# A change to a kernel

A Trainium2 kernel in Tile. Each change is traced through the code before it is run; then its result is given, and at the end why.

## The inputs

From the reference program:

~~~python
kernel_name = 'mk_conv_preact_d2_conv_nhwc768_6fa7ff'
def setup_inputs(seed: int = 0):
    np.random.seed(seed)
    _w = jnp.asarray
    def _rec_inputs():
        import jax
        import jax.numpy as jnp
        _gk = jax.random.key(seed)
        x = -0.0005963 + 1.001 * jax.random.normal(jax.random.fold_in(_gk, 1), (4, 32, 32, 768), jnp.float32)
        return x
    x = _rec_inputs()
    def _L0_conv_setup():
        import jax, jax.numpy as jnp
        import numpy as np
        NUM_HEADS = 12
        def _get_rel_pos(size: int, rel_pos: jnp.ndarray) -> jnp.ndarray:
            coords = jnp.arange(size)[:, None] - jnp.arange(size)[None, :] + (size - 1)
            return rel_pos[coords]
        key = jax.random.key(seed)
        ks = jax.random.split(key, 6)
        C = 768
        hd = C // NUM_HEADS
        H = W = 32
        x = jax.random.normal(ks[0], (4, H, W, C), dtype=jnp.float32)
        Wqkv = jax.random.normal(ks[1], (C, 3 * C), dtype=jnp.float32) * 0.02
        Wproj = jax.random.normal(ks[2], (C, C), dtype=jnp.float32) * 0.02
        bproj = jax.random.normal(ks[3], (C,), dtype=jnp.float32) * 0.02
        rel_pos_h = jax.random.normal(ks[4], (2 * H - 1, hd), dtype=jnp.float32) * 0.02
        rel_pos_w = jax.random.normal(ks[5], (2 * W - 1, hd), dtype=jnp.float32) * 0.02
        return {'x': x, 'Wqkv': Wqkv, 'Wproj': Wproj, 'bproj': bproj, 'rel_pos_h': rel_pos_h, 'rel_pos_w': rel_pos_w}
    _L0_conv_all = _L0_conv_setup()
    _L0_conv_in = {k: v for k, v in _L0_conv_all.items() if k in ('Wqkv', 'Wproj', 'bproj', 'rel_pos_h', 'rel_pos_w', )}
    del _L0_conv_all
    def _L1_conv_setup():
        import jax, jax.numpy as jnp
        import numpy as np
        NUM_HEADS = 12
        def _rel_index(size):
            return jnp.arange(size)[:, None] - jnp.arange(size)[None, :] + (size - 1)
        key = jax.random.key(seed)
        ks = jax.random.split(key, 7)
        B, H, W, C = (192, 14, 14, 768)
        d = C // NUM_HEADS
        L = 2 * 14 - 1
        return {'x': jax.random.normal(ks[0], (B, H, W, C), dtype=jnp.float32), 'qkv_w': jax.random.normal(ks[1], (3 * C, C), dtype=jnp.float32) * 0.02, 'qkv_b': jax.random.normal(ks[2], (3 * C,), dtype=jnp.float32) * 0.02, 'proj_w': jax.random.normal(ks[3], (C, C), dtype=jnp.float32) * 0.02, 'proj_b': jax.random.normal(ks[4], (C,), dtype=jnp.float32) * 0.02, 'rel_pos_h': jax.random.normal(ks[5], (L, d), dtype=jnp.float32) * 0.02, 'rel_pos_w': jax.random.normal(ks[6], (L, d), dtype=jnp.float32) * 0.02}
    _L1_conv_all = _L1_conv_setup()
    _L1_conv_in = {k: v for k, v in _L1_conv_all.items() if k in ('qkv_w', 'qkv_b', 'proj_w', 'proj_b', 'rel_pos_h', 'rel_pos_w', )}
    del _L1_conv_all
    return {
        "x": x,
        "L0_conv_Wqkv": _L0_conv_in["Wqkv"],
        "L0_conv_Wproj": _L0_conv_in["Wproj"],
        "L0_conv_bproj": _L0_conv_in["bproj"],
        "L0_conv_rel_pos_h": _L0_conv_in["rel_pos_h"],
        "L0_conv_rel_pos_w": _L0_conv_in["rel_pos_w"],
        "L1_conv_qkv_w": _L1_conv_in["qkv_w"],
        "L1_conv_qkv_b": _L1_conv_in["qkv_b"],
        "L1_conv_proj_w": _L1_conv_in["proj_w"],
        "L1_conv_proj_b": _L1_conv_in["proj_b"],
        "L1_conv_rel_pos_h": _L1_conv_in["rel_pos_h"],
        "L1_conv_rel_pos_w": _L1_conv_in["rel_pos_w"],
    }
~~~

## The kernel

This version passes the check below.

~~~python
from contextlib import ExitStack
import concourse.bass as bass
import concourse.tile as tile
from concourse import mybir
from concourse._compat import with_exitstack
from concourse.masks import make_identity
FP = mybir.dt.float32
AF = mybir.ActivationFunctionType
ALU = mybir.AluOpType
ENGINES = {getattr(mybir.EngineType, e) for e in ("PE", "DVE", "Activation", "Pool", "SP")}
P = 128
B, HW, C = 4, 32, 768
S = HW * HW
NH, D = 12, 64
NC = C // P
NT = S // P
NG, GS = 32, C // 32
EPS = 1e-5
SCALE = D ** -0.5
HALF = 512
LAYERS = 2
NP = NH // 2
FULL = 2 * HW - 1
BIG = 3.0e38
@with_exitstack
def attention_blocks(ctx: ExitStack, tc: tile.TileContext, a: dict, out: bass.AP):
    nc = tc.nc
    PSUM = bass.MemoryType.PSUM
    const = ctx.enter_context(tc.tile_pool(name="const", bufs=1))
    wpool = ctx.enter_context(tc.tile_pool(name="weights", bufs=3))
    wopool = ctx.enter_context(tc.tile_pool(name="wo", bufs=2))
    xpool = ctx.enter_context(tc.tile_pool(name="x", bufs=6))
    apool = ctx.enter_context(tc.tile_pool(name="attn", bufs=6))
    qkpool = ctx.enter_context(tc.tile_pool(name="qk", bufs=2))
    vpool = ctx.enter_context(tc.tile_pool(name="v", bufs=2))
    scpool = ctx.enter_context(tc.tile_pool(name="sc", bufs=6))
    tmppool = ctx.enter_context(tc.tile_pool(name="tmp", bufs=2))
    tbpool = ctx.enter_context(tc.tile_pool(name="tb", bufs=4))
    ptpool = ctx.enter_context(tc.tile_pool(name="pt", bufs=2))
    relpool = ctx.enter_context(tc.tile_pool(name="rel", bufs=2))
    xspool = ctx.enter_context(tc.tile_pool(name="xs", bufs=1))
    iopool = ctx.enter_context(tc.tile_pool(name="io", bufs=4))
    small = ctx.enter_context(tc.tile_pool(name="small", bufs=4))
    dram = ctx.enter_context(tc.tile_pool(name="scratch", bufs=1, space=bass.MemoryType.DRAM))
    dram2 = ctx.enter_context(tc.tile_pool(name="scratch2", bufs=2, space=bass.MemoryType.DRAM))
    ps_s = ctx.enter_context(tc.tile_pool(name="ps_s", bufs=2, space=PSUM))
    ps_m = ctx.enter_context(tc.tile_pool(name="ps_m", bufs=2, space=PSUM))
    mid = [dram.tile([C, S], FP, tag=f"mid{b}", name=f"mid{b}") for b in range(B)]
    srcs = [[a["x"][b] for b in range(B)], mid]
    dsts = [mid, [out[b] for b in range(B)]]
    images = [(l, b) for l in range(LAYERS) for b in range(B)]
    NI = len(images)
    NPAIR = NI * NP
    xn_of, w_of, wo_of = {}, {}, {}
    def load_x(im):
        l, b = images[im]
        xn_of[im] = [xpool.tile([P, S], FP, tag="xn", name=f"xn_{im}_{c}") for c in range(NC)]
        for c in range(NC):
            nc.sync.dma_start(out=xn_of[im][c], in_=srcs[l][b][c * P : (c + 1) * P, :])
    def load_w(g, which):
        im, pair = divmod(g, NP)
        src = a[f"wqkv{images[im][0]}"][pair].rearrange("k p (c o) -> k p c o", c=NC)
        w = wpool.tile([P, NC, P], FP, tag="w", name=f"w_{g}_{which}")
        w_of[g, which] = w
        nc.sync.dma_start(out=w, in_=src[which])
    load_x(0)
    for which in range(3):
        load_w(0, which)
    ident = const.tile([P, P], FP, tag="ident", name="ident")
    make_identity(nc, ident)
    grp = const.tile([P, NC, NG], FP, tag="grp", name="grp")
    nc.gpsimd.memset(grp, 1.0 / GS)
    grpT = const.tile([NG, C], FP, tag="grpT", name="grpT")
    nc.gpsimd.memset(grpT, 1.0)
    for sign, base in ((1, 0), (-1, GS - 1)):
        nc.gpsimd.affine_select(
            out=grp, in_=grp, compare_op=ALU.is_ge, fill=0.0, base=base,
            pattern=[[sign * P, NC], [-sign * GS, NG]], channel_multiplier=sign,
        )
        nc.gpsimd.affine_select(
            out=grpT, in_=grpT, compare_op=ALU.is_ge, fill=0.0, base=base,
            pattern=[[sign, C]], channel_multiplier=-sign * GS,
        )
    tabs = []
    for l in range(LAYERS):
        tab = const.tile([P, 2, 2 * HW], FP, tag=f"tab{l}", name=f"tab{l}")
        nc.gpsimd.memset(tab, 0.0)
        for i, ax in enumerate("hw"):
            src = a[f"rel{ax}{l}"]
            n = src.shape[1]
            nc.sync.dma_start(out=tab[:, i, FULL - n : FULL], in_=src)
            if n < FULL:
                nc.gpsimd.tensor_copy(
                    tab[:, i, : FULL - n],
                    tab[:, i, FULL - n : FULL - n + 1].to_broadcast([P, FULL - n]),
                )
        nc.gpsimd.tensor_scalar(tab, tab, 1.0 / SCALE, None, ALU.mult)
        tabs.append(tab.rearrange("p a r -> p (a r)"))
    bo = []
    for l in range(LAYERS):
        t = const.tile([P, NC], FP, tag=f"bo{l}", name=f"bo{l}")
        nc.sync.dma_start(out=t, in_=a[f"bo{l}"])
        bo.append(t)
    bqkv = const.tile([P, 3, NP], FP, tag="bqkv", name="bqkv")
    nc.sync.dma_start(out=bqkv, in_=a["bqkv1"].rearrange("p (k n) -> p k n", k=3))
    mv_of = {
        im: const.tile([P, NC, 2], FP, tag=f"mv{im}", name=f"mv_{im}") for im in range(NI)
    }
    half_stats = {}
    def stats(im, c, i, x):
        if i == 0:
            half_stats[im] = small.tile([P, 2, 6], FP, tag="st", name=f"st_{im}_{c}")
        st = half_stats[im]
        nc.vector.bn_stats(st[:, i, :], x)
        if i == 1:
            nc.vector.bn_aggr(mv_of[im][:, c, :], st.rearrange("p i s -> p (i s)"))
    def load_stats(im, c, i):
        l, b = images[im]
        x = xspool.tile([P, HALF], FP, tag="xs", name=f"xs_{im}_{c}_{i}")
        nc.sync.dma_start(out=x, in_=srcs[l][b][c * P : (c + 1) * P, i * HALF : (i + 1) * HALF])
        later.append(lambda: stats(im, c, i, x))
    def group_mean(cols, name):
        t = ps_m.tile([P, S], FP, tag="m", name=f"gm_{name}")
        for c in range(NC):
            nc.tensor.matmul(
                t[0:NG, 0:1], lhsT=grp[:, c, :], rhs=cols(c), start=(c == 0), stop=(c == NC - 1)
            )
        return t[0:NG, 0:1]
    def to_channels(g, name):
        t = ps_m.tile([P, S], FP, tag="m", name=f"gb_{name}")
        for c in range(NC):
            nc.tensor.matmul(
                t[:, c : c + 1], lhsT=grpT[:, c * P : (c + 1) * P], rhs=g, start=True, stop=True
            )
        return t[:, 0:NC]
    def norm(im):
        mv, n = mv_of[im], f"{im}"
        g = small.tile([NG, 4], FP, tag="g", name=f"g_{n}")
        mean = small.tile([P, NC], FP, tag="mean", name=f"mean_{n}")
        rstd = small.tile([P, NC], FP, tag="rstd", name=f"rstd_{n}")
        var = small.tile([P, NC], FP, tag="var", name=f"var_{n}")
        def means():
            nc.vector.tensor_copy(g[:, 0:1], group_mean(lambda c: mv[:, c, 0:1], f"mean_{n}"))
        def variances():
            nc.vector.tensor_copy(mean, to_channels(g[:, 0:1], f"mean_{n}"))
            nc.vector.tensor_tensor(var, mv[:, :, 0], mean, ALU.subtract)
            nc.vector.tensor_tensor(var, var, var, ALU.mult)
            nc.vector.tensor_tensor(var, var, mv[:, :, 1], ALU.add)
        def deviations():
            nc.vector.tensor_scalar(
                g[:, 1:2], group_mean(lambda c: var[:, c : c + 1], f"var_{n}"), EPS, None, ALU.add
            )
            nc.scalar.activation(g[:, 2:3], g[:, 1:2], AF.Sqrt)
            nc.vector.reciprocal(g[:, 3:4], g[:, 2:3])
        def spread():
            nc.vector.tensor_copy(rstd, to_channels(g[:, 3:4], f"rstd_{n}"))
        def apply(c):
            nc.vector.tensor_scalar(
                xn_of[im][c], xn_of[im][c], mean[:, c : c + 1], rstd[:, c : c + 1],
                ALU.subtract, ALU.mult,
            )
        return [means, variances, deviations, spread], apply
    qkv_of, v_of, rel_of, t_of = {}, {}, {}, {}
    def project_in(g, which, i):
        im, pair = divmod(g, NP)
        l = images[im][0]
        xn, w = xn_of[im], w_of[g, which]
        cols = slice(i * HALF, (i + 1) * HALF)
        if i == 0:
            pool, tag = (tmppool, "tmp") if which == 2 else (qkpool, "qk"[which])
            qkv_of[g, which] = pool.tile([P, S], FP, tag=tag, name=f"{'qkv'[which]}_{g}")
        to = qkv_of[g, which][:, cols]
        if which == 2:
            to = qkv_of[g, 2].rearrange("p (k j y) -> p y k j", y=4, k=NT)[:, 2 * i : 2 * i + 2]
        t = ps_m.tile([P, 2, HALF], FP, tag="m", name=f"pj_{g}_{which}_{i}")
        for c in range(NC):
            for a in range(2):
                rows = slice(a * D, (a + 1) * D)
                nc.tensor.matmul(
                    t[:, a, :], lhsT=w[rows, c, :], rhs=xn[c][rows, cols],
                    start=(c == 0), stop=(c == NC - 1),
                )
            if c < NC - 1:
                yield True
        t = [t[:, a, :] for a in range(2)]
        if which == 2:
            t = [x.rearrange("p (y k j) -> p y k j", y=2, k=NT) for x in t]
        if l == 0:
            nc.scalar.copy(to, t[0])
        else:
            nc.scalar.activation(to, t[0], AF.Identity, bias=bqkv[:, which, pair : pair + 1])
        nc.vector.tensor_tensor(to, t[1], to, ALU.add)
        if which == 0:
            (later if pair else early).append(lambda: positions(g, i))
        if which == 2 and i == 1:
            late.append(lambda: turn_values(g))
        if i == 1 and g + 1 < NPAIR:
            later.append(lambda: load_w(g + 1, which))
        if which == 2 and i == 1 and pair == NP - 1 and im + 1 < NI:
            early.append(lambda: load_x(im + 1))
        yield True
    def turn_values(g):
        v_of[g] = vpool.tile([P, NT, P], FP, tag="v", name=f"v_{g}")
        t = ps_m.tile([P, NT, P], FP, tag="m", name=f"vt_{g}")
        for k in range(NT):
            nc.tensor.transpose(t[:, k, :], qkv_of[g, 2][:, k * P : (k + 1) * P], ident)
        nc.scalar.copy(v_of[g], t)
    def positions(g, i):
        l = images[g // NP][0]
        q = qkv_of[g, 0]
        if i == 0:
            t_of[g] = dram2.tile([S, 2 * P], FP, tag="tdr", name=f"tdr_{g}")
            rel_of[g] = relpool.tile([P, 2, 2, NT, HW], FP, tag="rel", name=f"rel_{g}")
        ps = ps_m.tile([P, 2, 4, P], FP, tag="m", name=f"tp_{g}_{i}")
        for j in range(4):
            for h in range(2):
                rows = slice(h * D, (h + 1) * D)
                at = 4 * i + j
                nc.tensor.matmul(
                    ps[:, h, j, :], lhsT=q[rows, at * P : (at + 1) * P], rhs=tabs[l][rows, :],
                    start=True, stop=True,
                )
        t = tmppool.tile([P, 4, 2, P], FP, tag="tmp", name=f"t_{g}_{i}")
        nc.scalar.copy(t, ps.rearrange("p h j r -> p j h r"))
        td = t_of[g]
        nc.scalar.dma_start(
            out=td[i * HALF : (i + 1) * HALF, :].rearrange("(j p) r -> p j r", p=P),
            in_=t.rearrange("p j h r -> p j (h r)"),
        )
        if i == 1:
            later.append(lambda: diagonals(g))
    def diagonals(g):
        td = t_of[g]
        for h in range(2):
            for ax in range(2):
                for y in range(4):
                    at = HW * y * 2 * P + h * P + HW - 1 + 2 * HW * ax - (y if ax == 0 else 0)
                    src = bass.AP(
                        td.tensor, td.offset + at,
                        [[2 * P - ax, HW], [P * 2 * P - (4 if ax == 0 else 0), NT], [1, HW]],
                    )
                    nc.sync.dma_start(out=rel_of[g][32 * y : 32 * y + 32, h, ax, :, :], in_=src)
    sc_of, st_of, tb_of, pt_of, attn_of = {}, {}, {}, {}, {}
    def biases(g, n):
        rel = rel_of[g]
        for h in range(2):
            sc = scpool.tile([P, HW, HW], FP, tag="sc", name=f"sc_{g}_{n}_{h}")
            sc_of[g, n, h] = sc
            nc.gpsimd.tensor_tensor(
                sc, rel[:, h, 0, n, :].unsqueeze(2).to_broadcast([P, HW, HW]),
                rel[:, h, 1, n, :].unsqueeze(1).to_broadcast([P, HW, HW]), ALU.add,
            )
    def scores(g, n):
        q, k = qkv_of[g, 0], qkv_of[g, 1]
        ps = [ps_s.tile([P, S], FP, tag="s", name=f"s_{g}_{n}_{h}") for h in range(2)]
        for i in range(2):
            cols = slice(i * HALF, (i + 1) * HALF)
            for h in range(2):
                rows = slice(h * D, (h + 1) * D)
                nc.tensor.matmul(
                    ps[h][:, cols], lhsT=q[rows, n * P : (n + 1) * P], rhs=k[rows, cols],
                    start=True, stop=True,
                )
        scale = SCALE if g // NP < B else SCALE * SCALE
        st = small.tile([P, 3, 2], FP, tag="sm", name=f"sm_{g}_{n}")
        st_of[g, n] = st
        for h in range(2):
            sc = sc_of[g, n, h].rearrange("p y x -> p (y x)")
            nc.vector.tensor_tensor_reduce(
                out=sc, in0=ps[h], in1=sc, scale=-scale, scalar=BIG, op0=ALU.add, op1=ALU.min,
                accum_out=st[:, 0, h : h + 1],
            )
            nc.scalar.activation(
                sc, sc, AF.Exp, bias=st[:, 0, h : h + 1], scale=-1.0,
                accum_out=st[:, 1, h : h + 1],
            )
    def divide(g, n):
        st = st_of[g, n]
        nc.vector.reciprocal(st[:, 2, :], st[:, 1, :])
        for h in range(2):
            sc = sc_of[g, n, h].rearrange("p y x -> p (y x)")
            nc.gpsimd.tensor_scalar(sc, sc, st[:, 2, h : h + 1], 1.0, ALU.mult, ALU.mult)
    def turn(g, n):
        quarter, j = divmod(n, 2)
        for h in range(2):
            if j == 0:
                tb_of[h] = tbpool.tile([P, HW, 2, HW], FP, tag="tb", name=f"tb_{g}_{n}_{h}")
            tb = tb_of[h]
            nc.vector.transpose(tb[:, :, j, :], sc_of[g, n, h])
            if j == 1:
                td = dram2.tile([P, S * 2], FP, tag=f"td{h}", name=f"td_{g}_{n}_{h}")
                nc.sync.dma_start(out=td, in_=tb.rearrange("p k n i -> p (k n i)"))
                behind.append(lambda h=h, td=td: read_back(g, quarter, h, td))
    def read_back(g, quarter, h, td):
        pt = ptpool.tile([P, 4, NT, 2 * HW], FP, tag=f"pt{h}", name=f"pt_{g}_{quarter}_{h}")
        pt_of[g, quarter, h] = pt
        nc.sync.dma_start(
            out=pt.rearrange("p r k t -> p r (k t)"),
            in_=td.rearrange("(r j) (y t) -> (j y) r t", r=4, y=4),
        )
    def weigh(g, quarter):
        if quarter == 0:
            attn_of[g] = apool.tile([P, S], FP, tag="attn", name=f"attn_{g}")
        av = ps_m.tile([P, S], FP, tag="m", name=f"av_{g}_{quarter}")[:, : 2 * P]
        for k in range(NT):
            for h in range(2):
                rows = slice(h * D, (h + 1) * D)
                nc.tensor.matmul(
                    av[rows, :], lhsT=v_of[g][:, k, rows], rhs=pt_of[g, quarter, h][:, :, k, :],
                    start=(k == 0), stop=(k == NT - 1),
                )
        at = quarter * 2 * P
        nc.vector.tensor_copy(
            attn_of[g][:, at : at + 2 * P].rearrange("p (n r i) -> p r n i", n=2, r=4),
            av.rearrange("p (r n i) -> p r n i", n=2, r=4),
        )
    parts = [(im, p, o, i) for im in range(NI) for p in range(2) for o in range(NC) for i in range(2)]
    place = {part: at for at, part in enumerate(parts)}
    part_of, res_of = {}, {}
    fetched = 0
    def chunks(im, p):
        cut = NC // 2 if im + 1 < NI else NC - 1
        return (0, cut) if p == 0 else (cut, NC)
    def fetch(upto):
        nonlocal fetched
        while fetched <= min(upto, len(parts) - 1):
            im, p, o, i = parts[fetched]
            l, b = images[im]
            c0, c1 = chunks(im, p)
            if (p, o, i) == (0, 0, 0):
                part_of[im] = dram2.tile([C, S], FP, tag="part", name=f"part_{im}")
            if i == 0:
                w = wopool.tile([P, NC - 1, P], FP, tag="wo", name=f"wo_{im}_{p}_{o}")
                wo_of[im, p, o] = w
                nc.sync.dma_start(
                    out=w[:, : c1 - c0, :],
                    in_=a[f"wo{l}"][o][:, c0 * P : c1 * P].rearrange("p (c o) -> p c o", o=P),
                )
            res = iopool.tile([P, HALF], FP, tag="res", name=f"res_{im}_{p}_{o}_{i}")
            res_of[im, p, o, i] = res
            src = srcs[l][b] if p == 0 else part_of[im]
            nc.sync.dma_start(out=res, in_=src[o * P : (o + 1) * P, i * HALF : (i + 1) * HALF])
            fetched += 1
    def project_out(im, p, o, i):
        l, b = images[im]
        rows = slice(o * P, (o + 1) * P)
        cols = slice(i * HALF, (i + 1) * HALF)
        if im + 1 == NI:
            fetch(place[im, p, o, i] + 3)
        c0, c1 = chunks(im, p)
        w, res = wo_of[im, p, o], res_of[im, p, o, i]
        t = ps_m.tile([P, S], FP, tag="m", name=f"o_{im}_{p}_{o}_{i}")[:, :HALF]
        for c in range(c0, c1):
            nc.tensor.matmul(
                t, lhsT=w[:, c - c0, :], rhs=attn_of[im * NP + c][:, cols],
                start=(c == c0), stop=(c == c1 - 1),
            )
            if c < c1 - 1:
                yield True
        if p == 0:
            nc.vector.scalar_tensor_tensor(res, t, bo[l][:, o : o + 1], res, ALU.add, ALU.add)
        else:
            nc.vector.tensor_tensor(res, t, res, ALU.add)
        if p == 1 and l + 1 < LAYERS:
            stats(im + B, o, i, res)
        dst = part_of[im] if p == 0 else dsts[l][b]
        if im + 1 == NI:
            nc.sync.dma_start(out=dst[rows, cols], in_=res)
        else:
            early.append(lambda: nc.sync.dma_start(out=dst[rows, cols], in_=res))
            if i == 1:
                early.append(lambda: fetch(place[im, p, o, i] + 4))
        yield True
    early, later, late, behind = [], [], [], []
    def run(todo):
        while todo:
            todo.pop(0)()
    def prepare(g):
        return [(project_in(g, which, i), NC) for which in range(3) for i in range(2)]
    def put_out(im, p, groups):
        c0, c1 = chunks(im, p)
        return [(project_out(im, p, at // 2, at % 2), c1 - c0) for at in groups]
    def staged(f):
        f()
        return
        yield
    def left(groups):
        return sum(n for _, n in groups)
    def take(groups, n):
        while groups and n > 0:
            group, count = groups[0]
            if next(group, None) is None:
                groups.pop(0)
            else:
                groups[0] = (group, count - 1)
                n -= 1
        while groups and groups[0][1] == 0:
            for _ in groups.pop(0)[0]:
                pass
    with tc.manual_schedule(engines=ENGINES):
        for c in range(NC):
            for i in range(2):
                stats(0, c, i, xn_of[0][c][:, i * HALF : (i + 1) * HALF])
        stages, apply = norm(0)
        for stage in stages:
            stage()
        for c in range(NC):
            apply(c)
        todo = prepare(0)
        while todo:
            take(todo, 1)
            run(early)
        run(later)
        run(late)
        fetch(3)
        biases(0, 0)
        scores(0, 0)
        divide(0, 0)
        biases(0, 1)
        units = [(g, n) for g in range(NPAIR) for n in range(NT)]
        for at, (g, n) in enumerate(units):
            im, pair = divmod(g, NP)
            end = im + 1 == NI
            if n == 0:
                ins = prepare(g + 1) if g + 1 < NPAIR else []
                if pair < 3:
                    todo = ins + (put_out(im - 1, 1, range(4 * pair, 4 * pair + 4)) if im else [])
                elif pair < NP - 1:
                    todo = ins + ([] if end else put_out(im, 0, range(4 * pair - 12, 4 * pair - 8)))
                    if pair == NP - 2 and not end:
                        stages, apply = norm(im + 1)
                        for at_group, stage in enumerate(stages):
                            todo.insert(2 * at_group + 1, (staged(stage), 0))
                elif not end:
                    todo = put_out(im, 0, range(8, 12)) + ins
            if pair < 4 and im + 1 < B and n % 2 == 0 and n < 6:
                load_stats(im + 1, *divmod(3 * pair + n // 2, 2))
            if end and pair == NP - 1 and n == 3:
                todo = put_out(im, 0, range(12))
            run(early)
            early, later = later, early
            if at + 2 < len(units):
                biases(*units[at + 2])
            if at + 1 < len(units):
                scores(*units[at + 1])
            ready = late[:1]
            del late[:1]
            ready_reads = list(behind)
            behind.clear()
            turn(g, n)
            run(ready_reads)
            if at + 1 < len(units):
                divide(*units[at + 1])
            if not end and (pair, n) in ((NP - 2, 7), (NP - 1, 0), (NP - 1, 1)):
                for c in range(2):
                    apply(2 * ((n + 1) % NT) + c)
            take(todo, -(-left(todo) // (NT - n)))
            if n % 2 == 0 and at > 3:
                weigh(units[at - 4][0], units[at - 4][1] // 2)
            run(ready)
        weigh(NPAIR - 1, 2)
        run(early)
        run(later)
        run(behind)
        weigh(NPAIR - 1, 3)
        todo = put_out(NI - 1, 1, range(12))
        while todo:
            take(todo, 1)
            run(early)
def kernel(
    x, L0_conv_Wqkv, L0_conv_Wproj, L0_conv_bproj, L0_conv_rel_pos_h, L0_conv_rel_pos_w,
    L1_conv_qkv_w, L1_conv_qkv_b, L1_conv_proj_w, L1_conv_proj_b, L1_conv_rel_pos_h,
    L1_conv_rel_pos_w,
):
    import concourse.bacc as bacc
    import numpy as np
    from concourse.bass_utils import run_bass_kernel_spmd
    def by_pair(w):
        return w.reshape(NC, P, 3, NP, P).transpose(3, 2, 1, 0, 4).reshape(NP, 3, P, NC * P)
    def by_output(w):
        return w.reshape(NC, P, NC, P).transpose(2, 1, 0, 3).reshape(NC, P, NC * P)
    def table(r):
        r = np.asarray(r)[::-1].T
        return np.concatenate([r, r], axis=0)
    arrays = {
        "x": np.asarray(x).reshape(B, S, C).transpose(0, 2, 1),
        "wqkv0": by_pair(np.asarray(L0_conv_Wqkv)),
        "wqkv1": by_pair(np.asarray(L1_conv_qkv_w).T),
        "wo0": by_output(np.asarray(L0_conv_Wproj)),
        "wo1": by_output(np.asarray(L1_conv_proj_w).T),
        "bqkv1": np.asarray(L1_conv_qkv_b).reshape(3 * NP, P).T,
        "bo0": np.asarray(L0_conv_bproj).reshape(NC, P).T,
        "bo1": np.asarray(L1_conv_proj_b).reshape(NC, P).T,
        "relh0": table(L0_conv_rel_pos_h),
        "relw0": table(L0_conv_rel_pos_w),
        "relh1": table(L1_conv_rel_pos_h),
        "relw1": table(L1_conv_rel_pos_w),
    }
    arrays = {n: np.ascontiguousarray(v) for n, v in arrays.items()}
    nc = bacc.Bacc("TRN2", target_bir_lowering=False, num_devices=1)
    aps = {n: nc.dram_tensor(f"in_{n}", v.shape, FP, kind="ExternalInput").ap() for n, v in arrays.items()}
    out = nc.dram_tensor("out", (B, C, S), FP, kind="ExternalOutput").ap()
    with tile.TileContext(nc) as tc:
        attention_blocks(tc, aps, out)
    r = run_bass_kernel_spmd(nc, [{f"in_{n}": v for n, v in arrays.items()}], core_ids=[0])
    got = r.results[0]["out"]
    return np.ascontiguousarray(got.transpose(0, 2, 1)).reshape(B, HW, HW, C)
~~~

## The check

Each version is built for the chip and then run in the instruction-level simulator with its race detector on. The run must end, and the outputs must be finite and agree with the reference within bounds. A version can fail by a data race, a semaphore race, a deadlock, NaN or inf, wrong values, a read of memory that it has not written, or a refusal by the build. The simulator fills memory that was never written with NaN and refuses most reads of bytes that still belong to an earlier tile. Tile gives a tile its slot at its first write; tiles of one tag take their slots in the order in which the code first writes them, while other ready work may be reordered; a deadlock over slots is found when the kernel is built. The race detector takes semaphore waits and drains, with what follows from them, as order. Queue order serves between TensorE's matmuls and transposes, except in the row-tile case below; on another engine it does not order a compute instruction's write after an earlier compute instruction's read, whatever the distance. It also counts as data races, when nothing orders them, two engines on one PSUM bank and 32-partition quadrant, reads included; two matmuls from different row tiles of one tiling mode into one bank and quadrant; and two Pool instructions in which different Q7 cores both read or both write the same 16 partitions, the cores being counted from each operand's start partition. A wait on an engine's compute instruction covers its earlier compute instructions. Most reads of SBUF or PSUM bytes last written under another tensor's name are refused, padding included.

## Change 1, to the kernel above

~~~diff
--- before.py
+++ after.py
@@ -28,7 +28,7 @@
     PSUM = bass.MemoryType.PSUM
     const = ctx.enter_context(tc.tile_pool(name="const", bufs=1))
     wpool = ctx.enter_context(tc.tile_pool(name="weights", bufs=3))
-    wopool = ctx.enter_context(tc.tile_pool(name="wo", bufs=2))
+    wopool = ctx.enter_context(tc.tile_pool(name="wo", bufs=3))
     xpool = ctx.enter_context(tc.tile_pool(name="x", bufs=6))
     apool = ctx.enter_context(tc.tile_pool(name="attn", bufs=6))
     qkpool = ctx.enter_context(tc.tile_pool(name="qk", bufs=2))
@@ -70,7 +70,7 @@
     make_identity(nc, ident)
     grp = const.tile([P, NC, NG], FP, tag="grp", name="grp")
     nc.gpsimd.memset(grp, 1.0 / GS)
-    grpT = const.tile([NG, C], FP, tag="grpT", name="grpT")
+    grpT = const.tile([P, C], FP, tag="grpT", name="grpT")
     nc.gpsimd.memset(grpT, 1.0)
     for sign, base in ((1, 0), (-1, GS - 1)):
         nc.gpsimd.affine_select(
@@ -135,12 +135,13 @@
         return t[:, 0:NC]
     def norm(im):
         mv, n = mv_of[im], f"{im}"
-        g = small.tile([NG, 4], FP, tag="g", name=f"g_{n}")
+        g = small.tile([P, 4], FP, tag="g", name=f"g_{n}")
         mean = small.tile([P, NC], FP, tag="mean", name=f"mean_{n}")
         rstd = small.tile([P, NC], FP, tag="rstd", name=f"rstd_{n}")
         var = small.tile([P, NC], FP, tag="var", name=f"var_{n}")
         def means():
-            nc.vector.tensor_copy(g[:, 0:1], group_mean(lambda c: mv[:, c, 0:1], f"mean_{n}"))
+            nc.gpsimd.memset(g, 0.0)
+            nc.vector.tensor_copy(g[0:NG, 0:1], group_mean(lambda c: mv[:, c, 0:1], f"mean_{n}"))
         def variances():
             nc.vector.tensor_copy(mean, to_channels(g[:, 0:1], f"mean_{n}"))
             nc.vector.tensor_tensor(var, mv[:, :, 0], mean, ALU.subtract)
@@ -148,10 +149,10 @@
             nc.vector.tensor_tensor(var, var, mv[:, :, 1], ALU.add)
         def deviations():
             nc.vector.tensor_scalar(
-                g[:, 1:2], group_mean(lambda c: var[:, c : c + 1], f"var_{n}"), EPS, None, ALU.add
-            )
-            nc.scalar.activation(g[:, 2:3], g[:, 1:2], AF.Sqrt)
-            nc.vector.reciprocal(g[:, 3:4], g[:, 2:3])
+                g[0:NG, 1:2], group_mean(lambda c: var[:, c : c + 1], f"var_{n}"), EPS, None, ALU.add
+            )
+            nc.scalar.activation(g[0:NG, 2:3], g[0:NG, 1:2], AF.Sqrt)
+            nc.vector.reciprocal(g[0:NG, 3:4], g[0:NG, 2:3])
         def spread():
             nc.vector.tensor_copy(rstd, to_channels(g[:, 3:4], f"rstd_{n}"))
         def apply(c):
@@ -191,7 +192,7 @@
             nc.scalar.activation(to, t[0], AF.Identity, bias=bqkv[:, which, pair : pair + 1])
         nc.vector.tensor_tensor(to, t[1], to, ALU.add)
         if which == 0:
-            (later if pair else early).append(lambda: positions(g, i))
+            (later if pair else mid).append(lambda: positions(g, i))
         if which == 2 and i == 1:
             late.append(lambda: turn_values(g))
         if i == 1 and g + 1 < NPAIR:
@@ -290,11 +291,11 @@
             if j == 1:
                 td = dram2.tile([P, S * 2], FP, tag=f"td{h}", name=f"td_{g}_{n}_{h}")
                 nc.sync.dma_start(out=td, in_=tb.rearrange("p k n i -> p (k n i)"))
-                behind.append(lambda h=h, td=td: read_back(g, quarter, h, td))
-    def read_back(g, quarter, h, td):
+                behind.append(lambda queue=None, h=h, td=td: read_back(g, quarter, h, td, queue))
+    def read_back(g, quarter, h, td, queue=None):
         pt = ptpool.tile([P, 4, NT, 2 * HW], FP, tag=f"pt{h}", name=f"pt_{g}_{quarter}_{h}")
         pt_of[g, quarter, h] = pt
-        nc.sync.dma_start(
+        (queue or nc.sync).dma_start(
             out=pt.rearrange("p r k t -> p r (k t)"),
             in_=td.rearrange("(r j) (y t) -> (j y) r t", r=4, y=4),
         )
@@ -314,78 +315,87 @@
             attn_of[g][:, at : at + 2 * P].rearrange("p (n r i) -> p r n i", n=2, r=4),
             av.rearrange("p (r n i) -> p r n i", n=2, r=4),
         )
+    def cuts(im):
+        return [0, NC // 2, NC] if im + 1 < NI else [0, NC // 2, NC - 1, NC]
     parts = [(im, p, o, i) for im in range(NI) for p in range(2) for o in range(NC) for i in range(2)]
     place = {part: at for at, part in enumerate(parts)}
-    part_of, res_of = {}, {}
-    fetched = 0
-    def chunks(im, p):
-        cut = NC // 2 if im + 1 < NI else NC - 1
-        return (0, cut) if p == 0 else (cut, NC)
+    part_of, res_of, sum_of = {}, {}, {}
+    fetched = [0, 0]
     def fetch(upto):
-        nonlocal fetched
-        while fetched <= min(upto, len(parts) - 1):
-            im, p, o, i = parts[fetched]
+        while fetched[0] <= min(upto + 2, len(parts) - 1):
+            im, p, o, i = parts[fetched[0]]
+            c0, c1 = cuts(im)[p : p + 2]
+            if i == 0:
+                w = wopool.tile([P, NC // 2, P], FP, tag="wo", name=f"wo_{im}_{p}_{o}")
+                nc.sync.dma_start(
+                    out=w[:, : c1 - c0, :],
+                    in_=a[f"wo{images[im][0]}"][o][:, c0 * P : c1 * P].rearrange(
+                        "p (c o) -> p c o", o=P
+                    ),
+                )
+                for c in range(c0, c1):
+                    wo_of[im, o, c] = w[:, c - c0, :]
+            fetched[0] += 1
+        while fetched[1] <= min(upto, len(parts) - 1):
+            im, p, o, i = parts[fetched[1]]
             l, b = images[im]
-            c0, c1 = chunks(im, p)
             if (p, o, i) == (0, 0, 0):
                 part_of[im] = dram2.tile([C, S], FP, tag="part", name=f"part_{im}")
-            if i == 0:
-                w = wopool.tile([P, NC - 1, P], FP, tag="wo", name=f"wo_{im}_{p}_{o}")
-                wo_of[im, p, o] = w
-                nc.sync.dma_start(
-                    out=w[:, : c1 - c0, :],
-                    in_=a[f"wo{l}"][o][:, c0 * P : c1 * P].rearrange("p (c o) -> p c o", o=P),
-                )
             res = iopool.tile([P, HALF], FP, tag="res", name=f"res_{im}_{p}_{o}_{i}")
             res_of[im, p, o, i] = res
             src = srcs[l][b] if p == 0 else part_of[im]
             nc.sync.dma_start(out=res, in_=src[o * P : (o + 1) * P, i * HALF : (i + 1) * HALF])
-            fetched += 1
+            fetched[1] += 1
+    def fetch_last():
+        im = NI - 1
+        w = wpool.tile([P, NC, P], FP, tag="w", name="w_last")
+        src = a[f"wo{images[im][0]}"].rearrange("o p (c k) -> c p o k", c=NC)
+        nc.sync.dma_start(out=w, in_=src[NC - 1])
+        for o in range(NC):
+            wo_of[im, o, NC - 1] = w[:, o, :]
+            sum_of[o] = xpool.tile([P, S], FP, tag="xn", name=f"sum_{o}")
     def project_out(im, p, o, i):
         l, b = images[im]
         rows = slice(o * P, (o + 1) * P)
         cols = slice(i * HALF, (i + 1) * HALF)
-        if im + 1 == NI:
-            fetch(place[im, p, o, i] + 3)
-        c0, c1 = chunks(im, p)
-        w, res = wo_of[im, p, o], res_of[im, p, o, i]
+        c0, c1 = cuts(im)[p : p + 2]
         t = ps_m.tile([P, S], FP, tag="m", name=f"o_{im}_{p}_{o}_{i}")[:, :HALF]
         for c in range(c0, c1):
             nc.tensor.matmul(
-                t, lhsT=w[:, c - c0, :], rhs=attn_of[im * NP + c][:, cols],
+                t, lhsT=wo_of[im, o, c], rhs=attn_of[im * NP + c][:, cols],
                 start=(c == c0), stop=(c == c1 - 1),
             )
             if c < c1 - 1:
                 yield True
+        at_end = im + 1 == NI and p > 0
+        res = sum_of[o][:, cols] if at_end else res_of[im, p, o, i]
         if p == 0:
             nc.vector.scalar_tensor_tensor(res, t, bo[l][:, o : o + 1], res, ALU.add, ALU.add)
         else:
-            nc.vector.tensor_tensor(res, t, res, ALU.add)
+            add = res_of[im, p, o, i] if p == 1 else res
+            nc.vector.tensor_tensor(res, t, add, ALU.add)
         if p == 1 and l + 1 < LAYERS:
             stats(im + B, o, i, res)
         dst = part_of[im] if p == 0 else dsts[l][b]
-        if im + 1 == NI:
-            nc.sync.dma_start(out=dst[rows, cols], in_=res)
+        if at_end:
+            if p == 2:
+                nc.sync.dma_start(out=dst[rows, cols], in_=res)
         else:
             early.append(lambda: nc.sync.dma_start(out=dst[rows, cols], in_=res))
-            if i == 1:
-                early.append(lambda: fetch(place[im, p, o, i] + 4))
+        if i == 1 and p < 2:
+            early.append(lambda: fetch(place[im, p, o, i] + 4))
         yield True
-    early, later, late, behind = [], [], [], []
+    early, mid, later, late, behind = [], [], [], [], []
     def run(todo):
         while todo:
             todo.pop(0)()
     def prepare(g):
         return [(project_in(g, which, i), NC) for which in range(3) for i in range(2)]
     def put_out(im, p, groups):
-        c0, c1 = chunks(im, p)
+        c0, c1 = cuts(im)[p : p + 2]
         return [(project_out(im, p, at // 2, at % 2), c1 - c0) for at in groups]
-    def staged(f):
-        f()
-        return
-        yield
-    def left(groups):
-        return sum(n for _, n in groups)
+    def at_outputs(groups):
+        return groups[0][1] if groups and groups[0][1] <= NC // 2 else 0
     def take(groups, n):
         while groups and n > 0:
             group, count = groups[0]
@@ -407,11 +417,13 @@
         for c in range(NC):
             apply(c)
         todo = prepare(0)
-        while todo:
-            take(todo, 1)
-            run(early)
+        take(todo, 2 * NC)
+        mid.pop(0)()
+        take(todo, NC)
+        mid.pop(0)()
+        later.pop()()
+        take(todo, 2 * NC)
         run(later)
-        run(late)
         fetch(3)
         biases(0, 0)
         scores(0, 0)
@@ -422,21 +434,24 @@
             im, pair = divmod(g, NP)
             end = im + 1 == NI
             if n == 0:
-                ins = prepare(g + 1) if g + 1 < NPAIR else []
+                shares = [NC] * NT
+                ins = (todo if at == 0 else []) + (prepare(g + 1) if g + 1 < NPAIR else [])
                 if pair < 3:
+                    if im == 0:
+                        shares = [NC] * 6 + [0, NC] if pair == 0 else [NC] * 4 + [0, NC, 0, NC]
                     todo = ins + (put_out(im - 1, 1, range(4 * pair, 4 * pair + 4)) if im else [])
                 elif pair < NP - 1:
-                    todo = ins + ([] if end else put_out(im, 0, range(4 * pair - 12, 4 * pair - 8)))
-                    if pair == NP - 2 and not end:
+                    todo = ins + put_out(im, 0, range(4 * pair - 12, 4 * pair - 8))
+                    if pair == 3 and not end:
                         stages, apply = norm(im + 1)
-                        for at_group, stage in enumerate(stages):
-                            todo.insert(2 * at_group + 1, (staged(stage), 0))
-                elif not end:
+                else:
                     todo = put_out(im, 0, range(8, 12)) + ins
-            if pair < 4 and im + 1 < B and n % 2 == 0 and n < 6:
-                load_stats(im + 1, *divmod(3 * pair + n // 2, 2))
-            if end and pair == NP - 1 and n == 3:
-                todo = put_out(im, 0, range(12))
+                    if end:
+                        fetch_last()
+                        todo += put_out(im, 1, range(12)) + put_out(im, 2, range(0, 12, 2))
+                        shares = [6, 3, 3, 4, 2, 4, 2, 6]
+            if pair < 3 and im + 1 < B and n % 2 == 0:
+                load_stats(im + 1, *divmod(4 * pair + n // 2, 2))
             run(early)
             early, later = later, early
             if at + 2 < len(units):
@@ -445,28 +460,34 @@
                 scores(*units[at + 1])
             ready = late[:1]
             del late[:1]
+            run(mid)
             ready_reads = list(behind)
             behind.clear()
+            if pair == 3 and n % 2 and not end:
+                stages[n // 2]()
+            share = shares[n]
+            first = min(share, at_outputs(todo)) if n % 2 == 0 else 0
+            take(todo, first)
             turn(g, n)
             run(ready_reads)
             if at + 1 < len(units):
                 divide(*units[at + 1])
+            take(todo, share - first)
             if not end and (pair, n) in ((NP - 2, 7), (NP - 1, 0), (NP - 1, 1)):
                 for c in range(2):
                     apply(2 * ((n + 1) % NT) + c)
-            take(todo, -(-left(todo) // (NT - n)))
             if n % 2 == 0 and at > 3:
                 weigh(units[at - 4][0], units[at - 4][1] // 2)
             run(ready)
+        for read in behind:
+            read(nc.scalar)
         weigh(NPAIR - 1, 2)
-        run(early)
-        run(later)
-        run(behind)
-        weigh(NPAIR - 1, 3)
-        todo = put_out(NI - 1, 1, range(12))
         while todo:
             take(todo, 1)
             run(early)
+        weigh(NPAIR - 1, 3)
+        todo = put_out(NI - 1, 2, range(1, 12, 2))
+        take(todo, len(todo))
 def kernel(
     x, L0_conv_Wqkv, L0_conv_Wproj, L0_conv_bproj, L0_conv_rel_pos_h, L0_conv_rel_pos_w,
     L1_conv_qkv_w, L1_conv_qkv_b, L1_conv_proj_w, L1_conv_proj_b, L1_conv_rel_pos_h,
~~~

### Trace

1. The diff, in order:
- `wopool` goes from 2 to 3 bufs.
- `grpT` and `g` become 128 partitions. `means` adds a Pool memset of `g`, and the group writes are limited to `g[0:NG, ...]`.
- `positions` for pair 0 goes to a new list `mid`.
- `read_back` takes a queue.
- `chunks` becomes `cuts`, with three phases for the last image.
- `fetch` has two cursors. `fetch_last` uses tag "w" for weights and tag "xn" for `sum_of`.
- `project_out` accumulates phase 1 of the last image into `sum_of`.
- The prologue takes 30 of 36 steps.
- The loop uses `shares`, runs norm stages in pair 3, loads stats in pairs 0 to 2, and splits `take`.
- The tail is rewritten.

2. Space. A `wo` tile was 5*128*4 = 2560 B in 2 slots (5120 B). It is now 3*512 = 1536 B in 3 slots (4608 B). `grpT` and `g` keep their bytes per partition. No pool grows.

3. Does the new `mid` break the DRAM list of the same name? `srcs` and `dsts` captured the old list object before `early, mid, later, late, behind = ...` rebinds the name. Later code reaches that DRAM list only through `srcs` and `dsts`. The closures in `project_in` find the new list.

4. Norm operands. `to_channels(g[:, 0:1])` now contracts 128 rows. `nc.gpsimd.memset(g, 0.0)` writes all four columns before the copy into 0:32, so rows 32..127 of columns 0 and 3 are zero. For `grpT`, the first select keeps col - 24p >= 0. At p = 32 that needs col >= 768 and the maximum is 767, so those rows are zero. The sum is unchanged and nothing unwritten is read. Pool to DVE to PE order comes from Tile's semaphores on a tracked tile.

5. Prologue. `take(todo, 12)` finishes q halves 0 and 1, leaving `mid` = two positions and `later` = [load_w(1,0)]. `positions(0,0)` runs, then k half 0, then `positions(0,1)`, which appends diagonals. `later.pop()()` takes that last item, the diagonals. The next 12 steps finish k half 1 and v half 0. `run(later)` loads w(1,0) and w(1,1) over w(0,0) and w(0,1), both fully read. `biases(0,0)` and `scores(0,0)` have rel, q and k. v half 1 stays in `todo` and is prepended at at = 0. It finishes in n = 0, `turn_values(0)` runs at the end of n = 1, and the first weigh is at at = 4.

6. Do the shares match the work?
- Image 0 pair 0: 6+36 = 42 against 6*6+0+6 = 42.
- Image 0 pairs 1 and 2: 36 against 24+12 = 36.
- Elsewhere: 36+4*3 = 48 against 48.
- Last image pair 5: 12+24+6 = 42 against 30, with 12 left for the tail loop.

Every boundary falls on a group end: 6s for inputs, 3s for phases 0 and 1, then 4,2,4,2,6 over 2-step groups. So no "m" PSUM tile is half accumulated when weigh, positions or a norm stage claims a slot. `first` at even n also takes whole groups (3 or 2).

7. Late positions for pair 0 of the next image. In pair 5, q halves complete at n = 2 and 3. `run(mid)` issues positions at n = 3 and 4, after the swap. Diagonals then sit in `later` at n = 4, become `early` by the swap at n = 5, and run at the start of n = 6. `biases(*units[at + 2])` for (g+1, 0) also comes at n = 6, but after `run(early)`. That is tight, yet rel is written before it is read in program order. k ends at n = 5, before `scores(g+1, 0)` at n = 7. Tag "tmp" sees t, t, v at n = 3, 4, 6, with the previous v already turned.

8. Stats and norm. `divmod(4 * pair + n // 2, 2)` over 3 pairs and 4 even n covers c 0..5 with both halves. The last load, pair 2 n = 6, has its stats at n = 7, and the single xs slot is read before each next load. `stages[n // 2]()` runs at pair 3, n = 1,3,5,7. mv of images 4 to 7 comes from phase 1 of images 0 to 3, long before. Apply runs at (4,7), (5,0), (5,1) after `load_x` at pair 4 n = 6, and project_in starts at (5,2).

9. Fetch slots. `fetch(3)` brings weights for parts 0..5 (three tiles, three slots) and res 0..3 (four slots). After odd part q, `fetch(q+4)` wants weights through q+6, three output blocks, with the old block fully read. It wants res through q+4, with stores ahead of it in `early`. No slot waits on a later instruction. Middle: part 23 of image 6 fetches res through part 3 of image 7. Phase 1 res reads `part_of` rows stored at least eight parts earlier.

10. Last pair. n = 0: parts 8,9; n = 1: 10; n = 2: 11; n = 3: 12,13; n = 4: 14; n = 5: 15,16; n = 6: 17; n = 7: 18,19,20. Fetches run at n = 1 (to 13), 3 (15), 4 (17), 6 (19), 7 (21). Part 20 at n = 7 therefore has its res, and part 22 comes after `fetch(23)` in the tail. Phase 1 needs attn of pairs 3 and 4. The last weigh of pair 4 is at n = 2, and phase 1 starts at n = 3.

11. `fetch_last`. "o p (c k) -> c p o k", index 5, gives [p, o, k], which matches w [P, NC, P]. `w[:, o, :]` equals columns 640..767 of block o, the old chunk 5. Its slot held a w of g = 47, all read in pair 4. `sum_of` takes xn slots whose last reads were also in pair 4. Every half is written by phase 1 (`tensor_tensor(res, t, add)`) before phase 2 reads it. In the last image the input chunks are 0..2, 3..4 and 5, each once. The bias is added in phase 0 only.

12. Tail. `for read in behind: read(nc.scalar)` issues quarter 3's reads from a legal DMA queue. Its pt slot is quarter 1's, weighed at n = 6. `weigh(NPAIR - 1, 2)` uses pt read at n = 6 of the loop. Phase 2 even groups need columns 0..511, quarters 0 and 1, weighed at n = 4 and 6. Odd groups follow `weigh(NPAIR - 1, 3)`. `take(todo, len(todo))` is 6 steps for 6 one-step groups. Are stores stranded in `early` or `later`? Part 11's store ran at n = 3 and phase 2 stores directly, so none are.

13. attn slots, six. Pair 0 of the next image writes at n = 4, and its slot's readers (phase 0) ended at pair 5 n = 1. Pair 3 writes at n = 4, after phase 1 ended in pair 2. No cycle forms.

14. Weighing: no fault was found. The riskiest new access is the read of rel for the next image's first unit, closed by `run(early)` standing before `biases(*units[at + 2])` at n = 6. Next is `sum_of`, closed by the phase order in `todo`. The forecast is a pass.

Verdict before the run: it passes the check (chance of passing: 91 in 100).

### Result

The version passed the check. It also gave the right result on a Trainium2 chip.

## Why change 1 passed

A near version deadlocked:

~~~text
DeadlockException: Deadlock detected!
Tile wo_7_0_1_3_21694 (needed by I-21695, InstDMACopy from kernel.py::337) is waiting for a slot of tag 'wo' of pool 'wo' (bufs=3); all of that tag's slots are held by wo_7_0_0_0_21648, wo_7_0_0_3_21650, wo_7_0_1_0_21692.
If the tiles on a line above must be live at the same time, raise bufs= for their tag or give some of them another tag.
  line 510, in kernel: with tile.TileContext(nc) as tc:
~~~

From that version to this one (the hunks that bear on the fault; 5 others are left out):

~~~diff
--- before.py
+++ after.py
@@ -316,63 +316,73 @@
             av.rearrange("p (r n i) -> p r n i", n=2, r=4),
         )
+    def cuts(im):
+        return [0, NC // 2, NC] if im + 1 < NI else [0, NC // 2, NC - 1, NC]
     parts = [(im, p, o, i) for im in range(NI) for p in range(2) for o in range(NC) for i in range(2)]
     place = {part: at for at, part in enumerate(parts)}
-    part_of, res_of = {}, {}
-    fetched = 0
-    def chunks(im, p):
-        cut = NC // 2 if im + 1 < NI else NC - 1
-        return (0, cut) if p == 0 else (cut, NC)
+    part_of, res_of, sum_of = {}, {}, {}
+    fetched = [0, 0]
     def fetch(upto):
-        nonlocal fetched
-        while fetched <= min(upto, len(parts) - 1):
-            im, p, o, i = parts[fetched]
+        while fetched[0] <= min(upto + 2, len(parts) - 1):
+            im, p, o, i = parts[fetched[0]]
+            c0, c1 = cuts(im)[p : p + 2]
+            if i == 0:
+                w = wopool.tile([P, NC // 2, P], FP, tag="wo", name=f"wo_{im}_{p}_{o}")
+                nc.sync.dma_start(
+                    out=w[:, : c1 - c0, :],
+                    in_=a[f"wo{images[im][0]}"][o][:, c0 * P : c1 * P].rearrange(
+                        "p (c o) -> p c o", o=P
+                    ),
+                )
+                for c in range(c0, c1):
+                    wo_of[im, o, c] = w[:, c - c0, :]
+            fetched[0] += 1
+        while fetched[1] <= min(upto, len(parts) - 1):
+            im, p, o, i = parts[fetched[1]]
             l, b = images[im]
-            c0, c1 = chunks(im, p)
             if (p, o, i) == (0, 0, 0):
                 part_of[im] = dram2.tile([C, S], FP, tag="part", name=f"part_{im}")
-            if i == 0:
-                for c in range(c0, c1, 3):
-                    n = min(3, c1 - c)
-                    w = wopool.tile([P, 3, P], FP, tag="wo", name=f"wo_{im}_{p}_{o}_{c}")
-                    nc.sync.dma_start(
-                        out=w[:, :n, :],
-                        in_=a[f"wo{l}"][o][:, c * P : (c + n) * P].rearrange("p (c o) -> p c o", o=P),
-                    )
-                    for k in range(n):
-                        wo_of[im, p, o, c + k] = w[:, k, :]
             res = iopool.tile([P, HALF], FP, tag="res", name=f"res_{im}_{p}_{o}_{i}")
             res_of[im, p, o, i] = res
             src = srcs[l][b] if p == 0 else part_of[im]
             nc.sync.dma_start(out=res, in_=src[o * P : (o + 1) * P, i * HALF : (i + 1) * HALF])
-            fetched += 1
+            fetched[1] += 1
+    def fetch_last():
+        im = NI - 1
+        w = wpool.tile([P, NC, P], FP, tag="w", name="w_last")
+        src = a[f"wo{images[im][0]}"].rearrange("o p (c k) -> c p o k", c=NC)
+        nc.sync.dma_start(out=w, in_=src[NC - 1])
+        for o in range(NC):
+            wo_of[im, o, NC - 1] = w[:, o, :]
+            sum_of[o] = xpool.tile([P, S], FP, tag="xn", name=f"sum_{o}")
     def project_out(im, p, o, i):
         l, b = images[im]
         rows = slice(o * P, (o + 1) * P)
         cols = slice(i * HALF, (i + 1) * HALF)
-        if im + 1 == NI:
-            fetch(place[im, p, o, i] + 3)
-        c0, c1 = chunks(im, p)
-        res = res_of[im, p, o, i]
+        c0, c1 = cuts(im)[p : p + 2]
         t = ps_m.tile([P, S], FP, tag="m", name=f"o_{im}_{p}_{o}_{i}")[:, :HALF]
         for c in range(c0, c1):
             nc.tensor.matmul(
-                t, lhsT=wo_of[im, p, o, c], rhs=attn_of[im * NP + c][:, cols],
+                t, lhsT=wo_of[im, o, c], rhs=attn_of[im * NP + c][:, cols],
                 start=(c == c0), stop=(c == c1 - 1),
             )
             if c < c1 - 1:
                 yield True
+        at_end = im + 1 == NI and p > 0
+        res = sum_of[o][:, cols] if at_end else res_of[im, p, o, i]
         if p == 0:
             nc.vector.scalar_tensor_tensor(res, t, bo[l][:, o : o + 1], res, ALU.add, ALU.add)
         else:
-            nc.vector.tensor_tensor(res, t, res, ALU.add)
+            add = res_of[im, p, o, i] if p == 1 else res
+            nc.vector.tensor_tensor(res, t, add, ALU.add)
         if p == 1 and l + 1 < LAYERS:
             stats(im + B, o, i, res)
         dst = part_of[im] if p == 0 else dsts[l][b]
-        if im + 1 == NI:
-            nc.sync.dma_start(out=dst[rows, cols], in_=res)
+        if at_end:
+            if p == 2:
+                nc.sync.dma_start(out=dst[rows, cols], in_=res)
         else:
             early.append(lambda: nc.sync.dma_start(out=dst[rows, cols], in_=res))
-            if i == 1:
-                early.append(lambda: fetch(place[im, p, o, i] + 4))
+        if i == 1 and p < 2:
+            early.append(lambda: fetch(place[im, p, o, i] + 4))
         yield True
     early, mid, later, late, behind = [], [], [], [], []
@@ -426,17 +435,22 @@
             end = im + 1 == NI
             if n == 0:
-                ins = prepare(g + 1) if g + 1 < NPAIR else []
+                shares = [NC] * NT
+                ins = (todo if at == 0 else []) + (prepare(g + 1) if g + 1 < NPAIR else [])
                 if pair < 3:
+                    if im == 0:
+                        shares = [NC] * 6 + [0, NC] if pair == 0 else [NC] * 4 + [0, NC, 0, NC]
                     todo = ins + (put_out(im - 1, 1, range(4 * pair, 4 * pair + 4)) if im else [])
                 elif pair < NP - 1:
-                    todo = ins + ([] if end else put_out(im, 0, range(4 * pair - 12, 4 * pair - 8)))
+                    todo = ins + put_out(im, 0, range(4 * pair - 12, 4 * pair - 8))
                     if pair == 3 and not end:
                         stages, apply = norm(im + 1)
-                elif not end:
+                else:
                     todo = put_out(im, 0, range(8, 12)) + ins
+                    if end:
+                        fetch_last()
+                        todo += put_out(im, 1, range(12)) + put_out(im, 2, range(0, 12, 2))
+                        shares = [6, 3, 3, 4, 2, 4, 2, 6]
             if pair < 3 and im + 1 < B and n % 2 == 0:
                 load_stats(im + 1, *divmod(4 * pair + n // 2, 2))
-            if end and pair == NP - 1 and n == 3:
-                todo = put_out(im, 0, range(12))
             run(early)
             early, later = later, early
~~~

The easiest place to break is the `wo` slot count at the turn to image 7. After the last part of image 6, `fetch(place[im, p, o, i] + 4)` reaches residuals 0..3 and, through `upto + 2`, weights of parts 0..5. That is three output blocks. `cuts` bounds every fetched phase at `NC // 2` chunks and `fetch` makes one `[P, NC // 2, P]` tile per block, so three tiles meet three slots. Each later fetch follows an odd part, whose block is by then fully read.

The near version also had bufs=3, but its `chunks` gave image 7 five chunks in phase 0, and `for c in range(c0, c1, 3)` split them into two tiles per block. Fetching to part 3 needs four: the three holders named in the message and `wo_7_0_1_3`. The holders' readers are image 7's `project_out` groups, which that version put in `todo` only at pair 5, `n == 3`. Likely the waiting copy blocked the sync queue ahead of loads those readers depend on; the message names the slots, not that path. The version that passed also spreads phase 0 over pairs 3 to 5 and moves chunk 5 to `fetch_last` in tag "w". The rule, that a tile waits while all slots of its tag are held, comes from the message.

The trace in hindsight. The forecast was right. Step 9 decided it: three weight tiles for `fetch(3)`, and the same count after every odd part, image 6's last part included. Steps 10 and 11 close the other half, with parts 8 to 20 against fetches to 21 and "w" and "xn" slots whose readers ended in pair 4. Recounted: shares of 42, 36, 48 and 30 with 12 left, the n = 6 diagonals before `biases`, and 5120 B falling to 4608 B all agree. The pass settles the step 7 doubt about the tight rel read and the step 12 use of `nc.scalar` for the last reads. The trace named no fault, and none appeared.

To carry over. When a prefetch runs ahead across a phase or image boundary, count the tiles it first writes there, with that image's own chunk count, against bufs, and check that the holders' readers are issued before anything that queues behind the waiting load.
